# A change to a kernel

A Trainium2 kernel in raw Bass. Each change is traced through the code before it is run; then its result is given, and at the end why.

## The kernel

This version passes the check below. Parts that the changes do not touch are left out, as marked.

~~~python
from contextlib import ExitStack
import concourse.bass as bass
from concourse import mybir
ALU = mybir.AluOpType
ACT = mybir.ActivationFunctionType
AX_X = mybir.AxisListType.X
F32 = mybir.dt.float32
BF16 = mybir.dt.bfloat16
I32 = mybir.dt.int32
U32 = mybir.dt.uint32
P = 128
EPS = 1e-5
U_CAP = 50.0
DMA = 16
class Signal:
    def __init__(self, handle):
        self.handle, self.count = handle, 0
class Streams:
    def __init__(self, engines):
        self.lists = {e: [] for e in engines}
        self.passed = {}
    def put(self, engine, instruction, signal=None, by=1):
        self.lists[engine].append((instruction, signal, by))
        if signal is None:
            return None
        signal.count += by
        return signal, signal.count
    def wait(self, engine, *marks):
        for mark in marks:
            if mark is None:
                continue
            signal, value = mark
            if self.passed.get((engine, signal), 0) < value:
                self.passed[engine, signal] = value
                self.lists[engine].append((None, signal, value))
    def emit(self, name, engine):
        for instruction, signal, number in self.lists[name]:
            if instruction is None:
                engine.wait_ge(signal.handle, number)
                continue
            made = instruction(engine)
            if signal is not None:
                made.then_inc(signal.handle, number)
def wkv_moe(nc, x, ctx, decay, bonus, router, w1, w2, w3, out):
    B, T, D = x.shape
    E, _, FF = w1.shape
    TOPK = 2
    TOKENS = B * T
    UNIT = 512
    UT = UNIT // P
    UNITS = TOKENS // UNIT
    PER_ROW = T // UNIT
    J = D // P
    GROUPS = 2
    GT = TOKENS // GROUPS
    GTILES = GT // P
    GUNITS = UNITS // GROUPS
    KT = GT * TOPK // P + E - 1
    REGION = GT // P + 1
    GREG = E * REGION
    FC = FF // P
# ... lines 62 to 65 left out
    sorted_x = nc.dram_tensor("sorted_x", [GROUPS * GREG * P, D], BF16, kind="Internal").ap()
    expert_y = [nc.dram_tensor(f"expert_y{g}", [KT * P, D], BF16, kind="Internal").ap() for g in range(GROUPS)]
    residual = nc.dram_tensor("residual", [TOKENS, D], F32, kind="Internal").ap()
    with ExitStack() as stack:
        def sb(name, shape, dt):
            return stack.enter_context(nc.sbuf_tensor(name, shape, dt))
        def sig(name):
            return Signal(stack.enter_context(nc.semaphore(name)))
        w13_sb = sb("w13_sb", [P, E * J * 2 * FF], BF16)
        w2_sb = sb("w2_sb", [P, E * FC * D], BF16)
        XUNITS, NSLOTS = 3, 6
        XSLOTS = XUNITS * UT
# ... lines 78 to 80 left out
        ND = 3
# ... lines 82 to 87 left out
        LATE = UT * D * 2 // (J * 2 * FF)
        x_third = w13_sb[:, (E - LATE) * J * 2 * FF:].bitcast(F32).rearrange("p (i d) -> p i d", i=UT)
        assert UNITS % XUNITS == XUNITS - 1
        def x_unit(u):
            k = u % XUNITS
            return x_third if k == XUNITS - 1 else x_sb[:, k * UT:(k + 1) * UT, :]
        def x_tile(t):
            return x_unit(t // UT)[:, t % UT, :]
# ... lines 96 to 136 left out
        TAB = GTILES * (1 + TOPK) + 4 * E + KT * (4 + 2 * E)
        tab = sb("tab", [P, TAB], F32)
        XS, YB, PICKS = 8, 4, NSLOTS // TOPK
# ... lines 140 to 150 left out
        CB = len(res_slots)
        bank = [stack.enter_context(nc.psum_tensor(f"bank{i}", [P, 512], F32)) for i in range(8)]
        ps_e, ps_b, ps_x, ps_v, ps_score, ps_small = bank[0], bank[1], bank[2:4], bank[4:6], bank[6], bank[7]
        s_const, s_setup_dma, s_setup_pe, s_setup_dve, s_setup_act = map(
            sig, ("s_const", "s_setup_dma", "s_setup_pe", "s_setup_dve", "s_setup_act"))
        s_x = [sig(f"s_x_in{i}") for i in range(XSLOTS)]
        s_v = [sig(f"s_v_in{i}") for i in range(2 * UT)]
        s_spill = [sig(f"s_spill{i}") for i in range(2)]
        s_stats, s_norm1, s_nmr1, s_exp, s_ev, s_ev_dve = map(
            sig, ("s_stats", "s_norm1", "s_nmr1", "s_exp", "s_ev", "s_ev_dve"))
        s_te, s_tv, s_tx, s_router, s_back = map(sig, ("s_te", "s_tv", "s_tx", "s_router", "s_back"))
        s_scan, s_den, s_num, s_log, s_inv, s_y, s_x1t, s_x1 = map(
            sig, ("s_scan", "s_den", "s_num", "s_log", "s_inv", "s_y", "s_x1t", "s_x1"))
        s_sum_xy, s_x1t_act = sig("s_sum_xy"), sig("s_x1t_act")
        s_route, s_norm2, s_nmr2, s_soft, s_weight, s_xn, s_rank = map(
            sig, ("s_route", "s_norm2", "s_nmr2", "s_soft", "s_weight", "s_xn", "s_rank"))
        s_scatter = [sig(f"s_scatter{i}") for i in range(NSLOTS)]
        s_pad, s_w13 = sig("s_pad"), sig("s_w13")
        s_w2 = sig("s_w2")
        s_table, s_total = sig("s_table"), sig("s_total")
        s_xs = [sig(f"s_xs{i}") for i in range(XS)]
        s_h, s_silu, s_gate, s_ht, s_htc, s_yp, s_ya, s_yd = map(
            sig, ("s_h", "s_silu", "s_gate", "s_ht", "s_htc", "s_yp", "s_ya", "s_yd"))
        s_yout = [sig(f"s_yout{i}") for i in range(YB)]
# ... lines 175 to 178 left out
        S = Streams(("sync", "gpsimd", "scalar", "vector", "tensor"))
        put, wait = S.put, S.wait
        def diagonal(tile, compare, fill):
            made = put("gpsimd", lambda g: g.memset(tile[:, :], 1.0 - fill), s_const)
            wait("gpsimd", made)
            return put("gpsimd", lambda g: g.affine_select(
                out=tile[:, :], in_=tile[:, :], compare_op=compare, fill=fill, base=0,
                pattern=[[-1, P]], channel_multiplier=1), s_const)
# ... lines 187 to 235 left out
        for j in range(J):
            summed = put("tensor", lambda t, j=j: t.matmul(ps_small[:, 0:E], ones_f, router_t[:, j, 0:E],
                                                           start=(j == 0), stop=(j == J - 1)),
                         s_setup_pe if j == J - 1 else None)
        wait("vector", summed)
        router_summed = put("vector", lambda v: v.tensor_copy(router_sum[:, :], ps_small[:, 0:E]), s_setup_dve)
# ... lines 242 to 249 left out
        def load_w13(e, part):
            w = (w1, w3)[part]
            return put("gpsimd", lambda g: g.dma_start(
                w13[:, e, :, part * FF:(part + 1) * FF], w[e].rearrange("(c p) f -> p c f", p=P)), s_w13, DMA)
        def load_w2(e):
            return put("gpsimd", lambda g, e=e: g.dma_start(
                w2v[:, e, :, :], w2[e].rearrange("(c p) d -> p c d", p=P)), s_w2, DMA)
        x_in, v_in, stat, nrm, nmr, e_in, ev_in = {}, {}, {}, {}, {}, {}, {}
        te, tv, tx, den, num, inv, ym, x1t, x1m, routed_pe = {}, {}, {}, {}, {}, {}, {}, {}, {}, {}
        carried, scanned, added, spilled, squared, xn_m, scattered, copied_scores, route = (
            {}, {}, {}, {}, {}, {}, {}, {}, {})
        TENSOR_ADDS = (0, 1, 2, 3, 4, 5)
        N = UNITS * J
        def load_x(t):
            wait("sync", spilled.get(t // UT - XUNITS), xn_m.get(t - XSLOTS))
            x_in[t] = put("sync", lambda s: s.dma_start(x_tile(t), x_rows[t * P:(t + 1) * P, :]),
                          s_x[t % XSLOTS], DMA)
        def load_ctx(t):
            u, i = divmod(t, UT)
            wait("sync", tv.get((u - 2) * J + J - 1))
            v_in[t] = put("sync", lambda s: s.dma_start(ek_all[u % 2][:, 1, i, :], ctx_rows[t * P:(t + 1) * P, :]),
                          s_v[t % (2 * UT)], DMA)
        def first_norm(t):
            k = t % XSLOTS
            wait("vector", x_in[t], nmr.get(t - XSLOTS), nrm.get(t - XSLOTS))
            for h in range(2):
                mark = put("vector", lambda v, h=h: v.bn_stats(stats[:, t % 2, 6 * h:6 * h + 6],
                                                               x_tile(t)[:, h * 512:(h + 1) * 512]), s_stats)
            wait("vector", mark)
            stat[t] = put("vector", lambda v: v.bn_aggr(mv[:, k, :], stats[:, t % 2, :]), s_stats)
        def first_std(t):
            k = t % XSLOTS
            wait("scalar", stat[t], const, nmr.get(t - XSLOTS))
            mark = put("scalar", lambda a: a.activation(norm1[:, k, 0:1], mv[:, k, 1:2], ACT.Ln,
                                                        bias=eps_sb[:, 0:1]), s_norm1)
            wait("scalar", mark)
            nrm[t] = put("scalar", lambda a: a.activation(norm1[:, k, 1:2], norm1[:, k, 0:1], ACT.Exp,
                                                          scale=-0.5), s_norm1)
            wait("gpsimd", nrm[t], e_in.get((t - XSLOTS, 1)))
            nmr[t] = put("gpsimd", lambda g: g.tensor_scalar(norm1[:, k, 2:3], mv[:, k, 0:1], norm1[:, k, 1:2],
                                                             -1.0, ALU.mult, ALU.mult), s_nmr1)
        def half(h):
            return slice(h * D // 2, (h + 1) * D // 2)
        def exponential(t, h):
            u, i, k = t // UT, t % UT, t % XSLOTS
            wait("scalar", nmr[t], tv.get((u - 2) * J + J - 1))
            e_in[t, h] = put("scalar", lambda a: a.activation(
                ek_all[u % 2][:, 0, i, half(h)], x_tile(t)[:, half(h)], ACT.Exp,
                bias=norm1[:, k, 2:3], scale=norm1[:, k, 1:2]), s_exp)
        def weigh_ctx(t, h, engine="gpsimd", signal=s_ev):
            u, i = divmod(t, UT)
            wait(engine, e_in[t, h], v_in[t])
            buf = ek_all[u % 2]
            ev_in[t, h] = put(engine, lambda g: g.tensor_tensor(
                buf[:, 1, i, half(h)], buf[:, 0, i, half(h)], buf[:, 1, i, half(h)], ALU.mult), signal)
        def turn(n):
            u, j = divmod(n, J)
            buf = ek_all[u % 2]
            for part, (dst, marks, free, done, s) in enumerate((
                    (ps_e, e_in, den.get(n - 1), te, s_te), (ps_v[n % 2], ev_in, num.get(n - 2), tv, s_tv))):
                wait("tensor", const, free)
                if j % (J // 2) == 0:
                    wait("tensor", *(marks[u * UT + i, j // (J // 2)] for i in range(UT)))
                for i in range(UT):
                    done[n] = put("tensor", lambda t, i=i, dst=dst, part=part: t.transpose(
                        dst[:, i * P:(i + 1) * P], buf[:, part, i, j * P:(j + 1) * P], ident[:, :]),
                        s if i == UT - 1 else None)
        def turn_x(n):
            u, j = divmod(n, J)
            wait("tensor", x1t.get(n - 2))
            for i in range(UT):
                tx[n] = put("tensor", lambda t, i=i: t.matmul(
                    ps_x[n % 2][:, i * P:(i + 1) * P], x_unit(u)[:, i, j * P:(j + 1) * P], ident[:, :],
                    is_transpose=True, start=(i == 0), stop=(i == UT - 1 and not on_tensor(n)),
                    skip_group_check=True), s_tx if i == UT - 1 else None)
        def scan_exp(n):
            if (n // J) % PER_ROW:
                carried[n] = put("vector", lambda v: v.tensor_copy(
                    scan_sb[:, n % 2, :, 0:1], state[:, n % J, :].unsqueeze(2)), s_scan)
            scan(n, 0, ps_e, te[n])
        def scan(n, part, src, turned_m):
            j, first = n % J, (n // J) % PER_ROW == 0
            sums = scan_sb[:, n % 2, part, :]
            wait("vector", turned_m, carried.get(n))
            if first:
                put("vector", lambda v: v.tensor_copy(sums[:, 0:1], src[:, 0:1]), s_scan)
            scanned[n, part] = put("vector", lambda v: v.tensor_tensor_scan(
                out=sums[:, 1:UNIT + 1], data0=decay_k[:, j:j + 1].to_broadcast([P, UNIT]), data1=src[:, :],
                initial=0.0 if first else sums[:, 0:1], op0=ALU.mult, op1=ALU.add), s_scan)
        def add_bonus(n, part, src, dst, signal):
            j = n % J
            wait("vector", scanned[n, part])
            return put("vector", lambda v: v.scalar_tensor_tensor(
                out=dst[:, n % ND, :], in0=src[:, :], scalar=bonus_k[:, j:j + 1],
                in1=scan_sb[:, n % 2, part, 0:UNIT], op0=ALU.mult, op1=ALU.add), signal)
        def make_den(n):
            scan(n, 1, ps_v[n % 2], tv[n])
            wait("vector", ym.get(n - ND))
            den[n] = add_bonus(n, 0, ps_e, den_sb, s_den)
        def make_num(n):
            wait("vector", added.get(n - ND))
            num[n] = add_bonus(n, 1, ps_v[n % 2], num_sb, s_num)
            if (n // J) % PER_ROW < PER_ROW - 1:
                put("vector", lambda v: v.tensor_copy(
                    state[:, n % J, :].unsqueeze(2), scan_sb[:, n % 2, :, UNIT:UNIT + 1]), s_scan)
        def divide(n):
            j = n % J
            wait("scalar", den[n])
            mark = put("scalar", lambda a: a.activation(den_sb[:, n % ND, :], den_sb[:, n % ND, :], ACT.Ln,
                                                        scale=scale_k[:, j:j + 1]), s_log)
            wait("scalar", mark)
            inv[n] = put("scalar", lambda a: a.activation(den_sb[:, n % ND, :], den_sb[:, n % ND, :], ACT.Exp,
                                                          bias=shift_k[:, j:j + 1], scale=-1.0), s_inv)
        def quotient(n):
            wait("gpsimd", inv[n], num[n])
            ym[n] = put("gpsimd", lambda g: g.tensor_tensor(num_sb[:, n % ND, :], num_sb[:, n % ND, :],
                                                            den_sb[:, n % ND, :], ALU.mult), s_y)
        def on_tensor(n):
            return (n + 2) % J in TENSOR_ADDS and n < N - 2
        def add_residual(n):
            wait("vector", tx[n], ym[n], routed_pe.get(n - 2), router_summed, summed)
            x1t[n] = added[n] = put("vector", lambda v: v.tensor_tensor(
                x1t_sb[:, n % 2, :], ps_x[n % 2][:, :], num_sb[:, n % ND, :], ALU.add), s_x1t)
        def accumulate(n):
            wait("tensor", ym[n])
            added[n] = put("tensor", lambda t: t.matmul(
                ps_x[n % 2][:, :], ident[:, :], num_sb[:, n % ND, :], start=False, stop=True,
                skip_group_check=True), s_sum_xy)
        def keep_sum(n):
            wait("scalar", added[n], routed_pe.get(n - 2), summed)
            x1t[n] = put("scalar", lambda a: a.activation(x1t_sb[:, n % 2, :], ps_x[n % 2][:, :], ACT.Copy),
                         s_x1t_act)
        def turn_back(n):
            u, j = divmod(n, J)
            wait("tensor", x1t[n], x1m.get(n - 1))
            if j == 0:
                wait("tensor", copied_scores.get(u - 1))
# ... lines 387 to 390 left out
            for i in range(UT):
                routed_pe[n] = put("tensor", lambda t, i=i: t.transpose(
                    ps_b[:, i * P:(i + 1) * P], x1t_sb[:, n % 2, i * P:(i + 1) * P], ident[:, :]),
                    s_back if i == UT - 1 else None)
        def keep_x1(n):
            u, j = divmod(n, J)
            wait("scalar", routed_pe[n])
            x1m[n] = put("scalar", lambda a: a.activation(
                x_unit(u)[:, :, j * P:(j + 1) * P],
                ps_b[:, :].rearrange("p (i c) -> p i c", i=UT), ACT.Copy), s_x1)
        def spill(u):
            wait("sync", x1m[u * J + J - 1])
            spilled[u] = put("sync", lambda s: s.dma_start(
                residual[u * UNIT:(u + 1) * UNIT, :].rearrange("(i p) d -> p i d", p=P), x_unit(u)),
                s_spill[u % 2], DMA)
        def second_mean(u):
            wait("vector", routed_pe[u * J + J - 1], xn_m.get((u - 1) * UT + UT - 1))
            copied_scores[u] = put("vector", lambda v: v.tensor_copy(
                sc_sb[:, :, :], ps_score[:, 0:UT * R1].rearrange("p (i e) -> p i e", i=UT)), s_route)
            wait("vector", copied_scores[u])
            route["mean", u] = put("vector", lambda v: v.tensor_scalar(negmean[:, :], sc_sb[:, :, E], -1.0 / D,
                                                                       None, ALU.mult), s_route)
        def square(t):
            u, i = divmod(t, UT)
            wait("scalar", x1m[u * J + J - 1], route["mean", u], scattered.get(t - NSLOTS))
            squared[t] = put("scalar", lambda a: a.activation(
                xn_sb[:, t % NSLOTS, :], x_tile(t), ACT.Square, bias=negmean[:, i:i + 1],
                accum_out=sumsq[:, i:i + 1]), s_norm2)
        def second_std(u):
            wait("scalar", squared[u * UT + UT - 1], route.get(("soft", u - 1)))
            if u == UNITS - 1:
                put("scalar", lambda a: a.preload_act_table_set("natural_log_exp_and_others"))
            mark = put("scalar", lambda a: a.activation(norm2[:, 0, :], sumsq[:, :], ACT.Ln, scale=1.0 / D,
                                                        bias=eps_sb[:, 0:1]), s_norm2)
            wait("scalar", mark)
            route["std", u] = put("scalar", lambda a: a.activation(norm2[:, 1, :], norm2[:, 0, :], ACT.Exp,
                                                                   scale=-0.5), s_norm2)
            wait("gpsimd", route["std", u])
            route["nmr", u] = put("gpsimd", lambda g: g.tensor_tensor(norm2[:, 2, :], negmean[:, :], norm2[:, 1, :],
                                                                      ALU.mult), s_nmr2)
        def best_two(u):
            wait("vector", route["mean", u], route.get(("gap", u - 1)))
            for i in range(UT):
                mark = put("vector", lambda v, i=i: v.scalar_tensor_tensor(
                    out=score[:, i, :], in0=router_sum[:, :], scalar=negmean[:, i:i + 1],
                    in1=sc_sb[:, i, 0:E], op0=ALU.mult, op1=ALU.add), s_route)
            wait("vector", mark)
            for i in range(UT):
                mark = put("vector", lambda v, i=i: v.max(top[:, i, :], score[:, i, :]), s_route)
            wait("vector", mark)
            for i in range(UT):
                mark = put("vector", lambda v, i=i: v.max_index(top_i[:, i, :], top[:, i, :], score[:, i, :]),
                           s_route)
            route["best", u] = mark
        def choices(u):
            wait("vector", route["best", u])
            mark = put("vector", lambda v: v.tensor_copy(
                top_f[:, :, :], top_i[:, :, 0:TOPK].rearrange("p i k -> p k i")), s_route)
            wait("vector", mark)
            put("vector", lambda v: v.tensor_copy(
                expert_sb[:, u * UT:(u + 1) * UT, :], top_f[:, :, :].rearrange("p k i -> p i k")), s_route)
            for k in range(TOPK):
                mark = put("vector", lambda v, k=k: v.tensor_tensor(
                    chosen[:, k, :, :], iota_e[:, :].unsqueeze(1).to_broadcast([P, UT, E]),
                    top_f[:, k, :].unsqueeze(2).to_broadcast([P, UT, E]), ALU.is_equal), s_route)
            wait("vector", mark, route.get(("rank", u - 1)))
            mark = put("vector", lambda v: v.tensor_tensor(mask_b[:, :, :], chosen[:, 0, :, :], chosen[:, 1, :, :],
                                                           ALU.add), s_route)
            g = u % GUNITS
            wait("vector", mark, route.get(("total", u // GUNITS - 1)) if g == 0 else None)
            mark = put("vector", lambda v: v.tensor_reduce(
                unit_cnt[:, :], mask_b[:, :, :].rearrange("p i e -> p e i"), AX_X, ALU.add), s_route)
            wait("vector", mark)
            mark = put("vector", lambda v: v.tensor_tensor(
                before_cnt[:, g + 1, :], before_cnt[:, g, :], unit_cnt[:, :], ALU.add), s_route)
            route["mask", u] = mark
        def rank_tokens(u):
            wait("tensor", route["mask", u], route.get(("place", u - 1)), router_summed,
                 route.get(("counted", u // GUNITS - 1)))
            for i in range(UT):
                dst = ps_small[:, i * E:(i + 1) * E]
                put("tensor", lambda t, i=i, dst=dst: t.matmul(dst, before_b[:, :], mask_b[:, i, :],
                                                               start=True, stop=False, skip_group_check=True))
                for earlier in range(i):
                    put("tensor", lambda t, earlier=earlier, dst=dst: t.matmul(
                        dst, ones_b[:, :], mask_b[:, earlier, :], start=False, stop=False, skip_group_check=True))
                route["rank", u] = put("tensor", lambda t, dst=dst: t.matmul(
                    dst, ones_b[:, :], before_cnt[:, u % GUNITS, :], start=False, stop=True,
                    skip_group_check=True), s_rank)
        def normed_row(t):
            u, i = divmod(t, UT)
            wait("scalar", route["nmr", u], squared[t])
            xn_m[t] = put("scalar", lambda a: a.activation(
                xn_sb[:, t % NSLOTS, :], x_tile(t), ACT.Identity, bias=norm2[:, 2, i:i + 1],
                scale=norm2[:, 1, i:i + 1]), s_xn)
        def score_gap(u):
            wait("gpsimd", route["std", u], route["best", u])
            mark = put("gpsimd", lambda g: g.tensor_tensor(gap[:, 0, :], top[:, :, 1], top[:, :, 0], ALU.subtract),
                       s_soft)
            wait("gpsimd", mark)
            route["gap", u] = put("gpsimd", lambda g: g.tensor_tensor(gap[:, 0, :], gap[:, 0, :], norm2[:, 1, :],
                                                                      ALU.mult), s_soft)
        def weights(u):
            t0 = u * UT
            wait("scalar", route["gap", u])
            mark = put("scalar", lambda a: a.activation(gap[:, 1, :], gap[:, 0, :], ACT.Exp), s_weight)
            wait("scalar", mark)
            mark = put("scalar", lambda a: a.activation(gap[:, 2, :], gap[:, 1, :], ACT.Ln, bias=one_sb[:, 0:1]),
                       s_weight)
            wait("scalar", mark)
            mark = put("scalar", lambda a: a.activation(weight_sb[:, t0:t0 + UT, 0], gap[:, 2, :], ACT.Exp,
                                                        scale=-1.0), s_weight)
            wait("gpsimd", mark)
            route["soft", u] = put("gpsimd", lambda g: g.tensor_tensor(
                weight_sb[:, t0:t0 + UT, 1], weight_sb[:, t0:t0 + UT, 0], gap[:, 1, :], ALU.mult), s_soft)
        def places(u):
            g, t0 = u // GUNITS, u * UT
            wait("vector", route["rank", u])
            mark = put("vector", lambda v: v.tensor_tensor(
                place[:, :, :], ps_small[:, 0:UT * E].rearrange("p (i e) -> p i e", i=UT),
                region_row[:, g, :].unsqueeze(1).to_broadcast([P, UT, E]), ALU.add), s_route)
            route["place", u] = mark
            wait("vector", mark)
            for k in range(TOPK):
                mark = put("vector", lambda v, k=k: v.tensor_tensor(
                    picked[:, k, :, :], chosen[:, k, :, :], place[:, :, :], ALU.mult), s_route)
            wait("vector", mark)
            mark = put("vector", lambda v: v.tensor_reduce(
                place_f[:, :, :], picked[:, :, :, :].rearrange("p k i e -> p (k i) e"), AX_X, ALU.add), s_route)
            wait("vector", mark)
            route["rows", u] = put("vector", lambda v: v.tensor_copy(
                place_i[:, t0:t0 + UT, :], place_f[:, :, :].rearrange("p k i -> p i k")), s_route)
        def scatter(t, k):
            wait("gpsimd", route["rows", t // UT], xn_m[t])
            scattered[t] = put("gpsimd", lambda q: q.indirect_dma_start(
                out=sorted_x, out_offset=bass.IndirectOffsetOnAxis(ap=place_i[:, t, k:k + 1], axis=0),
                in_=xn_sb[:, t % NSLOTS, :], in_offset=None), s_scatter[t % NSLOTS], DMA)
        def count_group(g):
            u = (g + 1) * GUNITS - 1
            wait("tensor", route["place", u], route["mask", u])
            route["total", g] = put("tensor", lambda t: t.matmul(
                ps_small[:, 0:E], ones_b[:, :], before_cnt[:, GUNITS, :], start=True, stop=True), s_total)
        def pad_rows(g):
            wait("vector", route["total", g])
            route["counted", g] = put("vector", lambda v: v.tensor_copy(cnt_sb[:, g, :], ps_small[:, 0:E]), s_table)
            wait("vector", route["counted", g])
            mark = put("vector", lambda v: v.scalar_tensor_tensor(
                out=pad_f[:, :], in0=cnt_sb[:, g, :], scalar=float(g * GREG * P), in1=iota_p[:, :],
                op0=ALU.add, op1=ALU.add), s_table)
            wait("vector", mark)
            route["pad rows", g] = put("vector", lambda v: v.tensor_copy(pad_i[:, g, :], pad_f[:, :]), s_table)
        def pad_expert(g, e):
            wait("gpsimd", route["pad rows", g])
            route["pad", g] = put("gpsimd", lambda q: q.indirect_dma_start(
                out=sorted_x, out_offset=bass.IndirectOffsetOnAxis(ap=pad_i[:, g, e:e + 1], axis=0),
                in_=zero_b[:, :], in_offset=None), s_pad, DMA)
        def group_scattered(g):
            last = (g + 1) * GTILES
            return [scattered[t] for t in range(last - NSLOTS, last)]
        def table_steps(g):
            M = REGION - 1
            o = [0]
            def space(shape):
                size = 1
                for s in shape:
                    size *= s
                a = tab[:, o[0]:o[0] + size]
                o[0] += size
                return a.rearrange("p (a b) -> p a b", b=shape[-1]) if len(shape) > 1 else a
            C = GTILES * TOPK
            steps, tiles, upto, one, kk, past, row, exp_, used, move, shift, products = (
                space((M,)), space((E,)), space((E,)), space((E,)), space((KT,)), space((KT, E)), space((KT,)),
                space((KT,)), space((KT,)), space((E,)), space((C,)), space((KT * E,)))
            over, same, prod = (products[:, 0:n * m].rearrange("p (a b) -> p a b", b=m)
                                for n, m in ((E, M), (C, E), (KT, E)))
            assert o[0] <= TAB
            made = []
            def constants():
                wait("gpsimd", route.get(("table", g - 1)), route["counted", g])
                put("gpsimd", lambda q: q.iota(steps, pattern=[[P, M]], base=0, channel_multiplier=0,
                                               allow_small_or_imprecise_dtypes=True), s_const)
                put("gpsimd", lambda q: q.memset(one, 1.0), s_const)
                made.append(put("gpsimd", lambda q: q.iota(kk, pattern=[[1, KT]], base=0, channel_multiplier=0,
                                                           allow_small_or_imprecise_dtypes=True), s_const))
            rows_i = place_i[:, g * GTILES:(g + 1) * GTILES, :].rearrange("p t k -> p (t k)")
            group_experts = expert_sb[:, g * GTILES:(g + 1) * GTILES, :].rearrange("p t k -> p (t k)")
            arithmetic = [
                lambda v: v.tensor_tensor(over, cnt_sb[:, g, :].unsqueeze(2).to_broadcast([P, E, M]),
                                          steps.unsqueeze(1).to_broadcast([P, E, M]), ALU.is_gt),
                lambda v: v.tensor_reduce(tiles, over, AX_X, ALU.add),
                lambda v: v.tensor_tensor_scan(out=upto, data0=one, data1=tiles, initial=0.0,
                                               op0=ALU.mult, op1=ALU.add),
                lambda v: v.tensor_tensor(past, kk.unsqueeze(2).to_broadcast([P, KT, E]),
                                          upto.unsqueeze(1).to_broadcast([P, KT, E]), ALU.is_ge),
                lambda v: v.tensor_reduce(exp_, past, AX_X, ALU.add),
                lambda v: v.tensor_tensor(move, upto, tiles, ALU.subtract),
                lambda v: v.scalar_tensor_tensor(out=move, in0=move, scalar=float(P), in1=region_row[:, g, :],
                                                 op0=ALU.mult, op1=ALU.subtract),
                lambda v: v.tensor_tensor(same, group_experts.unsqueeze(2).to_broadcast([P, C, E]),
                                          iota_e[:, :].unsqueeze(1).to_broadcast([P, C, E]), ALU.is_equal),
                lambda v: v.tensor_tensor(same, same, move.unsqueeze(1).to_broadcast([P, C, E]), ALU.mult),
                lambda v: v.tensor_reduce(shift, same, AX_X, ALU.add),
                lambda v: v.tensor_scalar(tiles, tiles, -1.0, float(REGION), ALU.mult, ALU.add),
                lambda v: v.tensor_tensor(prod, past, tiles.unsqueeze(1).to_broadcast([P, KT, E]), ALU.mult),
                lambda v: v.tensor_reduce(row, prod, AX_X, ALU.add),
                lambda v: v.tensor_tensor(row, row, kk, ALU.add),
                lambda v: v.tensor_scalar(used, exp_, float(E), None, ALU.is_lt),
                lambda v: v.tensor_tensor(row, row, used, ALU.mult),
                lambda v: v.tensor_scalar(table_i[:, g, 0, :], row, float(P), float(g * GREG * P),
                                          ALU.mult, ALU.add),
                lambda v: v.tensor_scalar(table_i[:, g, 1, :], exp_, float(E - 1), None, ALU.min)]
            def step(fn):
                wait("vector", made[0])
                route["table", g] = put("vector", fn, s_table)
                wait("vector", route["table", g])
            def shift_rows():
                wait("vector", *group_scattered(g))
                route["shifted", g] = put("vector", lambda v: v.tensor_tensor(rows_i, rows_i, shift, ALU.add),
                                          s_table)
            return [constants] + [lambda fn=fn: step(fn) for fn in arithmetic] + [shift_rows]
        xs_in, hm, sm, gm, htm, htcm, ypm, yam, ydm, yout = {}, {}, {}, {}, {}, {}, {}, {}, {}, {}
        W13_E, W2_E = J * 2 * FF, FC * D
        KTS = KT * GROUPS
        AHEAD = XS - 2
        UP_BANKS, TURN_BANKS = (ps_e, ps_v[0]), (ps_v[1], ps_x[0])
        DOWN_BANKS = (ps_b, ps_x[1]), (ps_score, ps_small)
        ROUTED = 3
        def all_of(signal):
            return signal, signal.count
        def down_banks(k):
            return DOWN_BANKS[k % 2 if k >= ROUTED else 0]
        def row_of(engine, k):
            g, kk = divmod(k, KT)
            return engine.value_load(table_i[0:1, g, 0, kk:kk + 1], min_val=0,
                                     max_val=(GROUPS * GREG - 1) * P)
        def load_sorted(k):
            g = k // KT
            wait("sync", route["table", g], route["pad", g], *group_scattered(g), tv[N - 1], hm.get(k - XS))
            xs_in[k] = put("sync", lambda s: s.dma_start_transpose(
                out=xs_sb[:, k % XS, :, :], in_=sorted_x[bass.ds(row_of(s, k), P), :]), s_xs[k % XS], DMA)
        expert_of = {}
        def gate_up(k):
            g, kk = divmod(k, KT)
            wait("tensor", route["table", g], *map(all_of, (s_w13, s_w2)), xs_in[k], num[N - 1], gm.get(k - 2))
            for c in range(J):
                def go(t, c=c):
                    if c == 0:
                        expert_of[k] = t.value_load(table_i[0:1, g, 1, kk:kk + 1], min_val=0, max_val=E - 1)
                    return t.matmul(UP_BANKS[k % 2][:, :], xs_sb[:, k % XS, c, :],
                                    w13_sb[:, bass.ds(expert_of[k] * W13_E + c * 2 * FF, 2 * FF)],
                                    start=(c == 0), stop=(c == J - 1))
                hm[k] = put("tensor", go, s_h if c == J - 1 else None)
        def gate(k):
            wait("scalar", hm[k], gm.get(k - 2), added[N - 3], added[N - 2])
            sm[k] = put("scalar", lambda a: a.activation(silu_sb[:, k % 2, :], UP_BANKS[k % 2][:, 0:FF], ACT.Silu), s_silu)
            wait("vector", sm[k], htm.get(k - 2))
            gm[k] = put("vector", lambda v: v.tensor_tensor(h_sb[:, k % 2, :], silu_sb[:, k % 2, :],
                                                            UP_BANKS[k % 2][:, FF:2 * FF], ALU.mult), s_gate)
        def turn_h(k):
            wait("tensor", gm[k], htcm.get(k - 2), x1t[N - 2])
            dst = TURN_BANKS[k % 2][:, :].bitcast(BF16)
            for c in range(FC):
                htm[k] = put("tensor", lambda t, c=c: t.transpose(dst[:, c * P:(c + 1) * P],
                                                                  h_sb[:, k % 2, c * P:(c + 1) * P], ident_b[:, :]),
                             s_ht if c == FC - 1 else None)
            wait("vector", htm[k], ypm.get(k - 2))
            htcm[k] = put("vector", lambda v: v.tensor_copy(ht_sb[:, k % 2, :], dst[:, 0:FF]), s_htc)
        def down(k):
            banks, former = down_banks(k), k - 1 if k < ROUTED else k - 2
            wait("tensor", htcm[k], x1m[N - 1], x1t[N - 1], yam.get(former), ydm.get(former))
            if k == ROUTED:
                wait("tensor", route["counted", GROUPS - 1], copied_scores[UNITS - 1])
            for half in range(2):
                for c in range(FC):
                    ypm[k] = put("tensor", lambda t, half=half, c=c: t.matmul(
                        banks[half][:, :], ht_sb[:, k % 2, c * P:(c + 1) * P],
                        w2_sb[:, bass.ds(expert_of[k] * W2_E + c * D + half * 512, 512)],
                        start=(c == 0), stop=(c == FC - 1)), s_yp if c == FC - 1 else None)
            wait("scalar", ypm[k], yout.get(k - YB))
            yam[k] = put("scalar", lambda a: a.activation(y_sb[:, k % YB, 0:512], banks[0][:, :],
                                                          ACT.Copy), s_ya)
            wait("vector", ypm[k], yout.get(k - YB))
            ydm[k] = put("vector", lambda v: v.tensor_copy(y_sb[:, k % YB, 512:D], banks[1][:, :]), s_yd)
        def store_rows(k):
            wait("sync", yam[k], ydm[k])
            yout[k] = put("sync", lambda s: s.dma_start(
                expert_y[k // KT][k % KT * P:(k % KT + 1) * P, :], y_sb[:, k % YB, :]),
                          s_yout[k % YB], DMA)
        res_in, picks, sums_m, outs = {}, {}, {}, {}
        KEPT = (UNITS - 2) * UT
        def res_slot(t):
            return res_slots[t % CB] if t < KEPT else x_tile(t)
        def load_residual(t):
            if t < KEPT:
                wait("sync", num[N - 1], ym[N - 1], routed_pe[N - 1], *spilled.values(), outs.get(t - CB))
                res_in[t] = put("sync", lambda s: s.dma_start(res_slot(t), residual[t * P:(t + 1) * P, :]),
                                s_res[t % CB], DMA)
        def pick(t):
            g = t // GTILES
            wait("gpsimd", *(yout[k] for k in range((g + 1) * KT - YB, (g + 1) * KT)), sums_m.get(t - PICKS),
                 route["shifted", g])
            if t < PICKS:
                wait("gpsimd", *group_scattered(GROUPS - 1))
            for k in range(TOPK):
                picks[t] = put("gpsimd", lambda q, k=k: q.indirect_dma_start(
                    out=pick_sb[:, t % PICKS, k, :], out_offset=None, in_=expert_y[g],
                    in_offset=bass.IndirectOffsetOnAxis(ap=place_i[:, t, k:k + 1], axis=0)), s_pick[t % PICKS], DMA)
        def add_rows(t):
            wait("vector", picks[t], res_in.get(t), route["soft", t // UT])
            if t == KEPT:
                wait("vector", *(xn_m[t] for t in range(KEPT, TOKENS // P)))
            for k in range(TOPK):
                sums_m[t] = put("vector", lambda v, k=k: v.scalar_tensor_tensor(
                    out=res_slot(t), in0=pick_sb[:, t % PICKS, k, :], scalar=weight_sb[:, t, k:k + 1],
                    in1=res_slot(t), op0=ALU.mult, op1=ALU.add), s_sum)
                wait("vector", sums_m[t])
            wait("scalar", sums_m[t])
            slot = t % CB if t < KEPT else CB + t % 2
            outs[t] = put("scalar", lambda a: a.dma_start(out_rows[t * P:(t + 1) * P, :], res_slot(t)),
                          s_out[slot], DMA)
        def expert_step(m):
            if m < KTS:
                gate_up(m)
                gate(m)
            if 0 <= m - 1 < KTS:
                turn_h(m - 1)
            if 0 <= m - 2 < KTS:
                down(m - 2)
                store_rows(m - 2)
            if m + AHEAD < KTS:
                load_sorted(m + AHEAD)
        dispatched = {}
        NORMED = (7, 7, 8, 9)
        SCATTERS = {j: 1 for j in range(8, 16)}
        PADS = {j: 1 for j in range(12, 12 + E)}
        def finish(u, j):
            t0 = u * UT
            if j == 4:
                if u < UNITS - 2:
                    spill(u)
                best_two(u)
            if j == 5:
                choices(u)
            if 3 <= j < 6:
                square(t0 + j - 3)
            if j == 6:
                rank_tokens(u)
                square(t0 + 3)
                second_std(u)
            if j == (6 if u == UNITS - 1 else 9):
                score_gap(u)
                weights(u)
            for i, at in enumerate(NORMED):
                if j == at:
                    normed_row(t0 + i)
            if j == 8 and u % GUNITS == GUNITS - 1:
                count_group(u // GUNITS)
            if j == 9 and u % GUNITS == GUNITS - 1:
                pad_rows(u // GUNITS)
            if j == 7:
                places(u)
            for _ in range(SCATTERS.get(j, 0)):
                i, k = divmod(dispatched.setdefault(("scatters", u), 0), TOPK)
                scatter(t0 + i, k)
                dispatched["scatters", u] += 1
            if u % GUNITS == GUNITS - 1:
                for _ in range(PADS.get(j, 0)):
                    pad_expert(u // GUNITS, dispatched.setdefault(("pads", u), 0))
                    dispatched["pads", u] += 1
        EXPONENTIALS = (2, 3, 4, 5), (6, 8, 9, 10)
        def prepare(u, j):
            t0 = u * UT
            if j < UT:
                first_norm(t0 + j)
                first_std(t0 + j)
            for h in range(2):
                for i in range(UT):
                    if j == EXPONENTIALS[h][i]:
                        exponential(t0 + i, h)
                    if j == EXPONENTIALS[h][i] + 1:
                        weigh_ctx(t0 + i, h)
        for t in range(UT):
            load_x(t)
        for t in range(UT):
            load_ctx(t)
        for t in range(UT, 2 * UT):
            load_x(t)
        for t in range(UT, 2 * UT):
            load_ctx(t)
        for t in range(2 * UT, 3 * UT):
            load_x(t)
        for t in range(UT):
            first_norm(t)
            first_std(t)
            exponential(t, 0)
        for h in range(2):
            for t in range(UT):
                if h:
                    exponential(t, h)
                if t % 2 == 0 or h:
                    weigh_ctx(t, h)
                else:
                    weigh_ctx(t, h, "vector", s_ev_dve)
        late = [(e, part) for e in range(E - LATE) for part in range(2)]
        table = []
        last_weights = [lambda e=e: load_w2(e) for e in range(3)]
        last_weights += [lambda e=e, part=part: load_w13(e, part) for e in range(E - LATE, E) for part in range(2)]
        last_weights += [lambda e=e: load_w2(e) for e in range(3, E)]
        LATE_LOADS = (1, 2, 1, 2, 1, 2, 1, 2)
        FLUSH = 4
        for n in range(N + FLUSH):
            u, j = divmod(n, J)
            if n < N:
                turn(n)
                scan_exp(n)
            if u >= 1 and j == 3:
                second_mean(u - 1)
            if 0 <= n - 1 < N:
                quotient(n - 1)
            if 0 <= n - 2 < N:
                accumulate(n - 2) if on_tensor(n - 2) else add_residual(n - 2)
            if 0 <= n - 1 < N:
                turn_x(n - 1)
            if 0 <= n - 4 < N:
                keep_x1(n - 4)
            if 0 <= n - 3 < N:
                turn_back(n - 3)
            if n < N:
                make_den(n)
            for age in range(1, 4):
                if u >= age:
                    finish(u - age, j + (age - 1) * J)
            if u + 1 < UNITS:
                prepare(u + 1, j)
            if 1 <= u < UNITS:
                prepare(u, j + J)
            if 0 <= n - 2 < N and on_tensor(n - 2):
                keep_sum(n - 2)
            if n < N:
                make_num(n)
                divide(n)
            for i, at in enumerate(NORMED):
                v = u + 2 - at // J
                if j == at % J and 3 <= v < UNITS:
                    load_x(v * UT + i)
            if j == 1 and 2 <= u + 1 < UNITS:
                for i in range(UT):
                    load_ctx((u + 1) * UT + i)
            if late and n >= 2:
                load_w13(*late.pop(0))
            if u == UNITS - 1:
                wait("gpsimd", tv[u * J - 1])
                if j >= 2:
                    wait("gpsimd", xn_m[(UNITS - 2) * UT - 1], spilled[UNITS - 3])
                for _ in range(LATE_LOADS[j]):
                    last_weights.pop(0)()
            if n == (GUNITS + 1) * J + 2:
                table = table_steps(0)
            if table:
                table.pop(0)()
            if n == N:
                for k in range(AHEAD):
                    load_sorted(k)
            if n in (N, N + 1, N + FLUSH - 1):
                expert_step(min(n - N, 2))
        for m in range(FLUSH - 1, KTS + 3):
            for j in (2 * m - FLUSH + 2, 2 * m - FLUSH + 3):
                finish(UNITS - 2, j + J)
                finish(UNITS - 1, j)
            if m == KT // 2:
                table = table_steps(GROUPS - 1)
            if table:
                table.pop(0)()
                table.pop(0)() if table else None
            expert_step(m)
            if m == KT - 2:
                for t in range(CB):
                    load_residual(t)
            c, odd = divmod(m - KT - 3, 2)
            if c >= 0 and not odd and c < GTILES:
                pick(c)
            if c >= 1 and not odd and c - 1 < GTILES:
                add_rows(c - 1)
                load_residual(c - 1 + CB)
        for t in range(GTILES, TOKENS // P):
            pick(t)
            if t > GTILES:
                add_rows(t - 1)
                load_residual(t - 1 + CB)
        add_rows(TOKENS // P - 1)
        for s in (*s_out, *s_yout, *s_spill, *s_scatter, s_pad):
            wait("sync", (s, s.count))
        block = stack.enter_context(nc.Block())
        block.sync(lambda e: S.emit("sync", e))
        block.gpsimd(lambda e: S.emit("gpsimd", e))
        block.scalar(lambda e: S.emit("scalar", e))
        block.vector(lambda e: S.emit("vector", e))
        block.tensor(lambda e: S.emit("tensor", e))
_INS = ['x', 'ctx_2048', 'L0_xattn_w', 'L0_xattn_u', 'L0_ffn_router_w', 'L0_ffn_w1', 'L0_ffn_w2', 'L0_ffn_w3']
def kernel(**inputs):
    import numpy as _np
    import concourse.bacc as _bacc
    from concourse import mybir as _mybir
    from concourse.bass_utils import run_bass_kernel_spmd as _run
    nc = _bacc.Bacc("TRN2", target_bir_lowering=False, num_devices=1)
    arrays, args = {}, []
    for name in _INS:
        a = _np.ascontiguousarray(inputs[name])
        arrays[f"in_{name}_dram"] = a
        args.append(nc.dram_tensor(f"in_{name}_dram", a.shape, _mybir.dt.from_np(a.dtype), kind="ExternalInput").ap())
    out = nc.dram_tensor("out_0_dram", inputs['x'].shape, _mybir.dt.float32, kind="ExternalOutput").ap()
    wkv_moe(nc, *args, out)
    r = _run(nc, [arrays], core_ids=[0])
    return r.results[0]["out_0_dram"]
~~~

## The check

Each version is built for the chip and then run in the instruction-level simulator with its race detector on. The run must end, and the outputs must be finite and agree with the reference within bounds. A version can fail by a data race, a semaphore race, a deadlock, NaN or inf, wrong values, a read of memory that it has not written, or a refusal by the build. The simulator fills memory that was never written with NaN and refuses most reads of bytes that still belong to an earlier tile.

## Change 1, to the kernel above

~~~diff
--- before.py
+++ after.py
@@ -614,7 +614,7 @@
         AHEAD = XS - 2
         UP_BANKS, TURN_BANKS = (ps_e, ps_v[0]), (ps_v[1], ps_x[0])
         DOWN_BANKS = (ps_b, ps_x[1]), (ps_score, ps_small)
-        ROUTED = 3
+        ROUTED = 8
         def all_of(signal):
             return signal, signal.count
         def down_banks(k):
@@ -631,7 +631,7 @@
         expert_of = {}
         def gate_up(k):
             g, kk = divmod(k, KT)
-            wait("tensor", route["table", g], *map(all_of, (s_w13, s_w2)), xs_in[k], num[N - 1], gm.get(k - 2))
+            wait("tensor", route["table", g], all_of(s_w13), xs_in[k], num[N - 1], gm.get(k - 2))
             for c in range(J):
                 def go(t, c=c):
                     if c == 0:
@@ -657,7 +657,7 @@
             htcm[k] = put("vector", lambda v: v.tensor_copy(ht_sb[:, k % 2, :], dst[:, 0:FF]), s_htc)
         def down(k):
             banks, former = down_banks(k), k - 1 if k < ROUTED else k - 2
-            wait("tensor", htcm[k], x1m[N - 1], x1t[N - 1], yam.get(former), ydm.get(former))
+            wait("tensor", htcm[k], all_of(s_w2), x1m[N - 1], x1t[N - 1], yam.get(former), ydm.get(former))
             if k == ROUTED:
                 wait("tensor", route["counted", GROUPS - 1], copied_scores[UNITS - 1])
             for half in range(2):
@@ -737,8 +737,8 @@
                 rank_tokens(u)
                 square(t0 + 3)
                 second_std(u)
-            if j == (6 if u == UNITS - 1 else 9):
                 score_gap(u)
+            if j == (6 if u == UNITS - 1 else 7):
                 weights(u)
             for i, at in enumerate(NORMED):
                 if j == at:
@@ -757,7 +757,7 @@
                 for _ in range(PADS.get(j, 0)):
                     pad_expert(u // GUNITS, dispatched.setdefault(("pads", u), 0))
                     dispatched["pads", u] += 1
-        EXPONENTIALS = (2, 3, 4, 5), (6, 8, 9, 10)
+        EXPONENTIALS = (1, 2, 3, 4), (5, 6, 7, 8)
         def prepare(u, j):
             t0 = u * UT
             if j < UT:
@@ -854,9 +854,8 @@
             if n in (N, N + 1, N + FLUSH - 1):
                 expert_step(min(n - N, 2))
         for m in range(FLUSH - 1, KTS + 3):
-            for j in (2 * m - FLUSH + 2, 2 * m - FLUSH + 3):
-                finish(UNITS - 2, j + J)
-                finish(UNITS - 1, j)
+            finish(UNITS - 2, m + 1 + J)
+            finish(UNITS - 1, m + 1)
             if m == KT // 2:
                 table = table_steps(GROUPS - 1)
             if table:
~~~

### Trace

1. The diff, hunk by hunk.
- `ROUTED` goes 3 → 8: this moves the switch in `down_banks`, the `former` choice and the `k == ROUTED` waits. Banks: `ps_b`, `ps_x[1]`, `ps_score`, `ps_small`.
- `gate_up` waits only for `s_w13`; `down` gains `all_of(s_w2)`.
- `score_gap` moves to j=6 for every unit, and `weights` to j=7 (j=6 for the last). Buffers: `gap`, `norm2`, `top`, `weight_sb`.
- `EXPONENTIALS` becomes (1,2,3,4),(5,6,7,8): `ek_all`, `norm1`, `v_in`.
- The tail loop runs one `finish` index per m instead of two.

2. Sizes. `SCATTERS` covers j=8..15 for four tiles with TOPK=2, which fits J=8, D=1024. `LATE_LOADS` sums to 12, and `last_weights` has 3 + 2·LATE + (E−3) entries. With FF=256, LATE=2, so E=8. `UNITS % 3 == 2` fits UNITS=8, hence N=64, GUNITS=4, and KT=39 with GT=2048. These are inferences; the bank argument below needs only KTS above 8.

3. Weight waits. All `last_weights` are popped by n=63 and `gate_up(0)` is made at n=64, so `all_of(s_w13)` and `all_of(s_w2)` hold final counts. Of the weights, `gate_up` reads only those in `w13_sb`; the weights in `w2_sb` are read only in `down`, behind the new wait. The Trainium skill's DMA page warns that an intermediate count on a shared semaphore proves nothing, but the final total does. Closed.

4. Does an earlier `score_gap` overwrite something live? At j=6 it follows `second_std(u)`, and it waits `route["std", u], route["best", u]`. `second_std(u)` makes scalar wait `route.get(("soft", u - 1))`, the last reader of `gap[:,1]`. Before that product, gpsimd waited for the last mark of `weights(u-1)`, so the scalar reads of `gap` are finished. `best_two(u)` waits for `gap` of u−1 before rewriting `top`. `weights(u)` at j=7 waits `route["gap", u]`, already in the dictionary. Closed.

5. Exponentials. For unit u+1, `first_norm(t0+j)` at j=0..3 comes before the half-0 exponential of that tile at j=1..4, which waits `nmr[t]`. Half 1 runs at j=5..8 and its products at 6..9, so the last falls at j=1 of the unit itself. `turn` needs half-1 marks at j=4, and half-0 marks (products at j=2..5) at j=0 of the next unit. All exist.
Is `v_in` present for the first product, now at j=2? `load_ctx` for u+1 is made at the end of j=1. Yes. Tiles 2 and 3 of x are loaded at j=0 and j=1, and normed at j=2 and 3. The buffer guard `tv.get((u - 2) * J + J - 1)` names the preceding use of the same parity. Closed.

6. Tail loop. The n loop ends at n=67 with `finish(7,3)` and `finish(6,11)`. m=3 now gives `finish(6,12)` and `finish(7,4)`, then each index follows by one, so none is skipped. Unit 7: choices at m=4, rank at m=5, places at m=6, count at m=7, `pad_rows(1)` at m=8, scatters m=7..14, pads m=11..18. The group-1 table starts at m=19, and `load_sorted(39)` is made at m=33. Each name exists before use and no wait names later work on its own queue. `square(31)` at m=5 waits `scattered[25]`, made by n=67. No hang found.

7. Do `ps_score` and `ps_small` stay free of experts until routing ends? `down(8)` is made in step m=10 and waits `route["counted", 1]` (m=8) and `copied_scores[7]` (n=67). Bank pair 1 is first used by k=9, behind those waits on the tensor queue. Closed.

8. Bank rotation under `DOWN_BANKS[k % 2 if k >= ROUTED else 0]` and `former = k - 1 if k < ROUTED else k - 2`:
- k=0..7: pair 0, former k−1. Guarded.
- k=8: 8 % 2 = 0, pair 0 again, former 6.
- k=9: pair 1, first use.
- k=10: pair 0, former 8. Guarded.
With 3, k=3 went to pair 1 and k=4 to pair 0 with former 2, so the odd value mattered. Now k=7 and k=8 share `ps_b` and `ps_x[1]`, and `down(8)` names only `yam[6]`, `ydm[6]`. Does another wait order the reads of k=7 first?

9. Queues around it. Step 9: tensor does gate_up(9), turn_h(8), down(7); scalar `sm[9]`, `yam[7]`; vector `gm[9]`, `htcm[8]`, `ydm[7]`. Step 10: tensor does gate_up(10), turn_h(9), down(8).
- gate_up(10) waits `gm[8]` and `xs_in[10]`. That load was made at m=4, before sync's `store_rows(7)`.
- turn_h(9) waits `gm[9]`, `htcm[7]`. `gm[9]` precedes `ydm[7]` on vector and depends on `sm[9]`, which precedes `yam[7]` on scalar.
- down(8) waits `htcm[8]`, itself ahead of `ydm[7]`, and `counted` from m=8, also ahead.
- `finish` at m=10 calls with (6,19) and (7,11) and makes no tensor instruction.
None passes `yam[7]` or `ydm[7]`.

10. So the `start=True` matmuls of k=8 into `ps_b` and `ps_x[1]` are unordered with scalar's read of `banks[0]` and vector's of `banks[1]` for k=7. The Trainium skill's PSUM page says a TensorE write and a ScalarE or VectorE read on one bank and quadrant must be kept apart by semaphore. The eight matmuls of gate_up(10) may give time, but no order.

11. The omitted part of `turn_back` belongs to n < N; its last call precedes step 10 and cannot supply this wait.

12. Weighing: the weight split, gap timing, exponentials and tail schedule close. The one fault is the even `ROUTED`, which puts k=7 and k=8 in one bank pair while `former` skips to 6. The missing edge exists on every schedule, even if timing keeps the values right. The forecast is a reported data race on `ps_b` or `ps_x[1]` at `down(8)`.

Verdict before the run: it fails with a data race (chance of passing: 4 in 100).

### Result

The version failed with a data race.

~~~text
PsumBankConflict: PSUM bank conflict (core 0): PE WRITE(bank1) and the earlier Activation READ(bank1) both use PSUM bank 1, partitions 0-31, and nothing orders them: the earlier instruction is Activation instruction #494 and engine PE is only synchronized with Activation instructions through #493.
Prior Instruction I-3651 : ACT Activation wait:S[s_yout3]>=16 out=[dt.bfloat16@ek_odd_set+11264:[[16384, 128], [1, 512]]] in=[dt.float32@bank1_set:[[512, 128], [1, 512]], 0, 1, 0] func=ActivationFunctionType.Copy  update:S[s_ya]++1
Current Instruction I-9281 :  PE Matmult out=[dt.float32@bank1_set:[[512, 128], [1, 512]]] in=[dt.bfloat16@w2_sb_set:R[PE_tmp_9279][[16384, 128], [1, 512]], dt.bfloat16@num_sb_set+2048:[[3072, 128], [1, 128]]] start_tensor_calc=True stop_tensor_calc=False tile_size=(128, 128) tile_position=(0, 0) 
~~~

## Trying a fix

Steps 8 to 10 found this. `bank1` is `ps_b`; the prior read's `s_yout3>=16` marks `yam[7]`, Activation #494, while PE is synchronized through #493 when `down(8)` writes. With `ROUTED = 8`, `former` must still be k - 1 at the switch, covering `ps_x[1]` too.

~~~diff
--- before.py
+++ after.py
@@ -657,5 +657,5 @@
             htcm[k] = put("vector", lambda v: v.tensor_copy(ht_sb[:, k % 2, :], dst[:, 0:FF]), s_htc)
         def down(k):
-            banks, former = down_banks(k), k - 1 if k < ROUTED else k - 2
+            banks, former = down_banks(k), k - 1 if k <= ROUTED else k - 2
             wait("tensor", htcm[k], all_of(s_w2), x1m[N - 1], x1t[N - 1], yam.get(former), ydm.get(former))
             if k == ROUTED:
~~~

`down(8)` now waits `yam[7]` and `ydm[7]`, both made in step 9, so neither pair-0 bank is rewritten early and no wait names later work. `down(9)` opens pair 1 behind the routing waits, and `down(10)` names k=8. No semaphore count or space changes. The remaining risk is a later fault hidden in the stretched tail: scatters until m=14, pads until m=18, the table from m=19. Those orders close on the printed lines, so passing is likely. Chance of passing: 91 in 100.

The patched version passed the check.

The run confirms that `down(8)` behind `yam[7]` and `ydm[7]` passes the simulator's check; the patched version was not run on a chip. The patch cures the fault, adds no order that pair 0 does not need at `ROUTED = 8`, and keeps every hunk of the change. It holds for an odd switch index too, where `down(ROUTED)` would only wait for `yam` and `ydm` of k - 1 one step before pair 0 needs them. No other printed line had to change for the check to pass.

## Why change 1 failed

The code's own reuse order decides the case: a matmul with `start=True` may enter a bank only after the last readers of that bank have finished. The Trainium skill's PSUM page adds that a TensorE write and a ScalarE or VectorE read of one bank and quadrant must be semaphore-guarded. Before the change the odd `ROUTED = 3` protected these lines, since the switch then fell on a pair that no earlier `down` had used. A chip is exposed too: an overlap raises `PSUM_COLLISION`, and an early write replaces unread results.

The trace in hindsight. Step 8 decided it, by tabulating pair and `former` for k=7 and k=8; step 9 then showed that no other wait passes `yam[7]`. Both hold. Step 2's sizes were inferred, since the shapes are not printed; the verdict needs only that `KTS` is above 8, while the pad and table indices in step 6 and in the try rest on them. Step 11 rested safely on the printed call condition, since `turn_back` ends before `down(8)`. The failing run reports the race on `ps_b` only; the one on `ps_x[1]` follows from the printed lines. The patched version keeps the `all_of(s_w2)` move, the gap timing, the exponentials and the tail schedule, and its pass supports the closings of steps 3 to 6 in the simulator.

To carry over. When the index at which a buffer rotation switches from one pair to two is moved, tabulate bank and awaited predecessor for the items on both sides of the switch. With `k % 2` and `former = k - 2`, an even switch index reuses the pair of k-1 without waiting for it.
